# A change to a kernel

A Trainium2 kernel in Tile for eight cores. Each change is traced through the code before it is run; then its result is given, and at the end why.

## The inputs

From the reference program:

~~~python
kernel_name = 'mk_xattn_ffn_d1_seqx_r2_272f84'
~~~

The reference program's inputs, by name, type and shape, before any split over the cores:

~~~text
x: bfloat16 [2, 1024, 2048]
ctx_4096: bfloat16 [2, 2048, 2048]
L0_xattn_x1_scale: bfloat16 [1]
L0_xattn_x1_zp: bfloat16 [1]
L0_xattn_x2_scale: bfloat16 [1]
L0_xattn_x2_zp: bfloat16 [1]
L0_ffn_W_base: bfloat16 [2048, 2048]
L0_ffn_b_base: bfloat16 [2048]
L0_ffn_W_router: bfloat16 [8, 2048]
L0_ffn_lora_A: bfloat16 [8, 16, 2048]
L0_ffn_lora_B: bfloat16 [8, 2048, 16]
~~~

## The kernel

This version passes the check below.

~~~python
from contextlib import ExitStack
import concourse.bass as bass
import concourse.tile as tile
from concourse import mybir
from concourse.masks import make_identity
from concourse.libnrt import PhysicalAddress, get_dma_mask_from_physical, logical_to_physical_core_id
BF = mybir.dt.bfloat16
FP16 = mybir.dt.float16
F32 = mybir.dt.float32
U32 = mybir.dt.uint32
OP = mybir.AluOpType
AF = mybir.ActivationFunctionType
ET = mybir.EngineType
def input_shard_spec():
    return {
        "x": ("core_a", ("core_b", "hbm"), None),
        "ctx_4096": ("core_a", None, None),
        "L0_ffn_lora_A": (None, None, ("core_a", "core_b", "hbm")),
        "L0_ffn_W_router": (None, ("core_a", "core_b", "hbm")),
    }
def kernel(tc, ins, outs):
    nc = tc.nc
    x = ins["x"][:].flatten_outer_dims()
    ctx = ins["ctx_4096"][:].flatten_outer_dims()
    W = ins["L0_ffn_W_base"][:]
    bvec = ins["L0_ffn_b_base"][:]
    Wr = ins["L0_ffn_W_router"][:]
    lA = ins["L0_ffn_lora_A"][:].rearrange("e r d -> (e r) d")
    lB = ins["L0_ffn_lora_B"][:]
    out = outs[0][:].flatten_outer_dims()
    outv = out.rearrange("(r t p) d -> t p r d", r=8, t=2)
    NK = 16
    groups = [list(range(8))]
    def after(a, b):
        tc.add_manual_dep(
            a.ins,
            b.ins.name,
            mybir.DependencyInfo(mybir.DependencyClass.Sync, mybir.DependencyReason.DATA),
            reason="order",
        )
    with (
        tc.sbuf_pool(name="big", bufs=1) as big,
        tc.sbuf_pool(name="sm", bufs=1) as sm,
        tc.psum_pool(name="ps", bufs=8) as psp,
        tc.manual_schedule(engines={ET.PE, ET.DVE, ET.Activation, ET.Pool, ET.SP}),
    ):
        xs = [sm.tile([128, 2048], BF, name=f"xs{t}") for t in range(2)]
        qs = sm.tile([128, 4], BF, name="qs")
        qn = ("L0_xattn_x1_scale", "L0_xattn_x2_scale", "L0_xattn_x1_zp", "L0_xattn_x2_zp")
        for c in range(4):
            (nc.scalar if c % 2 else nc.sync).dma_start(
                out=xs[0][:, 512 * c : 512 * c + 512], in_=x[0:128, 512 * c : 512 * c + 512]
            )
        def load_q(i, eng):
            eng.dma_start(out=qs[:, i : i + 1], in_=ins[qn[i]][:].partition_broadcast(128))
        load_q(0, nc.gpsimd)
        load_q(1, nc.gpsimd)
        load_q(2, nc.scalar)
        ctxs = [big.tile([128, 2, 2048], BF, name=f"ctx{p}") for p in range(8)]
        ctx_loads = []
        def load_ctx(k):
            ctx_loads.append(nc.sync.dma_start(out=ctxs[k // 2][:, k % 2, :], in_=ctx[128 * k : 128 * k + 128, :]))
        load_ctx(0)
        load_q(3, nc.sync)
        nc.sync.dma_start(out=xs[1][:], in_=x[128:256, :])
        pid = nc.sync.partition_id()
        Wn = big.tile([128, 2, 2048], BF, name="Wn")
        def load_w(ob):
            n = 32 if ob else 64
            for i in range(128 // n):
                nc.sync.dma_start(
                    out=Wn[n * i : n * i + n, ob, :], in_=W[bass.ds(pid * n + 1024 * ob + 8 * n * i, n), :]
                )
        lBn = sm.tile([128, 2, 8, 16], BF, name="lBn")
        lAn = sm.tile([128, 256], BF, name="lAn")
        Wrn = sm.tile([8, 256], BF, name="Wrn")
        load_ctx(1)
        load_w(0)
        load_w(1)
        load_ctx(2)
        load_ctx(3)
        lb = [(0, 0), (0, 1), (1, 0), (1, 1), (1, 2), (1, 3)]
        for k in range(4, 10):
            load_ctx(k)
            ob, i = lb[k - 4]
            n = 32 if ob else 64
            nc.sync.dma_start(
                out=lBn[n * i : n * i + n, ob],
                in_=lB[:, bass.ds(pid * n + 1024 * ob + 8 * n * i, n), :].rearrange("e o r -> o e r"),
            )
        nc.sync.dma_start(out=lAn[:], in_=lA)
        nc.sync.dma_start(out=Wrn[:], in_=Wr)
        for k in range(10, NK):
            load_ctx(k)
        bias = sm.tile([128, 2048], BF, name="bias")
        bias_loads = []
        def load_bias(c0, c1):
            bias_loads.append(nc.sync.dma_start(out=bias[:, c0:c1], in_=bvec[c0:c1].partition_broadcast(128)))
        load_bias(512, 2048)
        identb = sm.tile([128, 128], BF, name="identb")
        ident16 = sm.tile([128, 128], FP16, name="ident16")
        iota8 = sm.tile([128, 8], F32, name="iota8")
        mhalf = sm.tile([128, 1], F32, name="mhalf")
        sh = sm.tile([128, 4], F32, name="sh")
        st1 = sm.tile([128, 21], F32, name="st1b")
        warm = sm.tile([128, 1], F32, name="warm")
        nc.gpsimd.memset(mhalf[:], -0.5)
        nc.scalar.activation(warm[:], mhalf[:], AF.Identity, bias=mhalf[:], scale=1.0)
        make_identity(nc, ident16[:])
        nc.gpsimd.tensor_copy(identb[:], ident16[:])
        nc.gpsimd.memset(st1[:, 18:19], 512.0)
        for e in range(8):
            nc.gpsimd.memset(iota8[:, e : e + 1], float(e))
        sc = sm.tile([128, 4], F32, name="sc")
        inv = sm.tile([128, 2], F32, name="inv")
        zo = sm.tile([128, 2], F32, name="zo")
        nzo = sm.tile([128, 2], F32, name="nzo")
        s12 = sm.tile([128, 1], F32, name="s12")
        nsz = sm.tile([128, 1], F32, name="nsz")
        ssq = sm.tile([128, 1], F32, name="ssq")
        def scalars():
            nc.vector.tensor_copy(sc[:, 0:2], qs[:, 0:2])
            nc.vector.tensor_scalar(zo[:, 0:1], qs[:, 2:3], 1024.0, None, OP.add)
            nc.vector.reciprocal(inv[:], sc[:, 0:2])
            nc.vector.tensor_scalar(zo[:, 1:2], qs[:, 3:4], 1024.0, None, OP.add)
            nc.vector.tensor_scalar(nzo[:], zo[:], -1.0, None, OP.mult)
            nc.vector.tensor_tensor(s12[:], sc[:, 0:1], sc[:, 1:2], OP.mult)
            nc.vector.tensor_tensor(nsz[:], s12[:], nzo[:, 1:2], OP.mult)
        xqT = [sm.tile([128, NK, 128], FP16, name=f"xqT{t}") for t in range(2)]
        x1 = [sm.tile([128, 2048], F32, name=f"x1_{t}") for t in range(2)]
        xq = [sm.tile([128, 2048], FP16, name=f"xq{t}") for t in range(2)]
        st = [sm.tile([128, 4, 6], F32, name=f"st{t}") for t in range(4)]
        mv = [sm.tile([128, 2], F32, name=f"mv{t}") for t in range(4)]
        ve = [sm.tile([128, 1], F32, name=f"ve{t}") for t in range(4)]
        rs = [sm.tile([128, 1], F32, name=f"rs{t}") for t in range(4)]
        nm = [sm.tile([128, 1], F32, name=f"nm{t}") for t in range(4)]
        B = [sm.tile([128, 1], F32, name=f"B{t}") for t in range(2)]
        def x_bn(t, c):
            dst = st1[:, 6 * c : 6 * c + 6] if t else st[0][:, c, :]
            nc.vector.bn_stats(dst, xs[t][:, 512 * c : 512 * c + 512])
        def x1_part_act():
            src = xs[1][:, 1536:2048]
            junk = x1[1][:, 0:512]
            nc.scalar.activation(sh[:, 0:1], src[:, 0:1], AF.Identity, scale=-1.0)
            nc.scalar.activation(junk, src, AF.Identity, bias=sh[:, 0:1], scale=1.0, accum_out=sh[:, 1:2])
            nc.scalar.activation(junk, src, AF.Square, bias=sh[:, 0:1], scale=1.0, accum_out=sh[:, 2:3])
        def x1_part_stats():
            nc.vector.scalar_tensor_tensor(sh[:, 3:4], sh[:, 1:2], 1.0 / 512, sh[:, 1:2], OP.mult, OP.mult)
            nc.vector.scalar_tensor_tensor(st1[:, 19:20], sh[:, 1:2], 1.0 / 512, sh[:, 0:1], OP.mult, OP.subtract)
            nc.vector.tensor_tensor(st1[:, 20:21], sh[:, 2:3], sh[:, 3:4], OP.subtract)
        def rstd(i):
            nc.vector.bn_aggr(mv[i][:], st1[:] if i == 1 else st[i][:])
            if i < 2:
                nc.vector.tensor_scalar(ve[i][:], mv[i][:, 1:2], 1e-5, ssq[:], OP.add, OP.mult)
            else:
                nc.vector.tensor_scalar(ve[i][:], mv[i][:, 1:2], 1e-5, None, OP.add)
            nc.gpsimd.tensor_tensor(rs[i][:], ve[i][:], mhalf[:], OP.pow)
        def x_b(t):
            nc.vector.scalar_tensor_tensor(B[t][:], mv[t][:, 0:1], rs[t][:], zo[:, 0:1], OP.mult, OP.subtract)
        def x_q(t, k0, n):
            sl = slice(128 * k0, 128 * (k0 + n))
            nc.vector.tensor_scalar(xq[t][:, sl], xs[t][:, sl], rs[t][:], B[t][:], OP.mult, OP.subtract)
            nc.vector.tensor_scalar(xq[t][:, sl], xq[t][:, sl], 1024.0, 1279.0, OP.max, OP.min)
        def tr(src, k0, n):
            pt = psp.tile([128, n, 128], FP16, name="ps", tag="ps")
            for k in range(n):
                nc.tensor.transpose(pt[:, k, :], src[:, 128 * (k0 + k) : 128 * (k0 + k) + 128], ident16[:])
            return pt
        def x_ev(t, k0, n, pt, eng="a"):
            if eng == "v":
                nc.vector.tensor_scalar(xqT[t][:, k0 : k0 + n, :], pt[:], nzo[:, 0:1], None, OP.add)
                return
            nc.scalar.activation(xqT[t][:, k0 : k0 + n, :], pt[:], AF.Identity, bias=nzo[:, 0:1], scale=1.0)
        def x_tr(t, k0, n, eng="a"):
            x_ev(t, k0, n, tr(xq[t], k0, n), eng)
        rsum = [sm.tile([128, 1], F32, name=f"rsum{t}") for t in range(2)]
        corr = [sm.tile([128, 1], F32, name=f"corr{t}") for t in range(2)]
        def xc_rowsum(t):
            nc.scalar.activation(
                x1[t][:].bitcast(FP16)[:, 0:2048], xq[t][:], AF.Identity, bias=nzo[:, 0:1], scale=1.0, accum_out=rsum[t][:]
            )
        def xc_add(t):
            nc.vector.tensor_tensor(corr[t][:], rsum[t][:], nsz[:], OP.mult)
            nc.vector.tensor_scalar(x1[t][:], xs[t][:], corr[t][:], None, OP.add)
        WTm = big.tile([128, 4, 17, 64], BF, name="WTm")
        ATm = sm.tile([128, 2, 136], BF, name="ATm")
        WTa = [big.tile([128, 8, 17 * 64], BF, name=f"WTa{j}") for j in range(4)]
        ATa = sm.tile([128, 8, 2 * 136], BF, name="ATa")
        def w_tr(ob, gs=(0, 1)):
            pts = []
            for g in gs:
                pt = psp.tile([128, 8, 2, 64], BF, name="ps", tag="ps")
                for kk in range(8):
                    k = 8 * g + kk
                    nc.tensor.transpose(
                        pt[:, kk].rearrange("p j i -> p (j i)"), Wn[:, ob, 128 * k : 128 * k + 128], identb[:]
                    )
                pts.append(pt)
            return pts
        def w_ev(ob, g, pt):
            nc.scalar.copy(
                WTm[:, 2 * ob : 2 * ob + 2, 8 * g : 8 * g + 8, :].rearrange("p j k i -> p k j i"), pt[:]
            )
        def prep_lora():
            pt = psp.tile([128, 1024], BF, name="ps", tag="ps")
            for ob in range(2):
                nc.tensor.transpose(
                    pt[:, 128 * ob : 128 * ob + 128], lBn[:, ob].rearrange("p e r -> p (e r)"), identb[:]
                )
            for kk in range(2):
                nc.tensor.transpose(pt[:, 256 + 128 * kk : 384 + 128 * kk], lAn[:, 128 * kk : 128 * kk + 128], identb[:])
                nc.tensor.transpose(
                    pt[:, 512 + 8 * kk : 520 + 8 * kk], Wrn[:, 128 * kk : 128 * kk + 128], identb[0:8, 0:8]
                )
            nc.scalar.copy(WTm[:, :, 16, :], pt[:, 0:256].rearrange("p (j i) -> p j i", j=4))
            nc.scalar.copy(ATm[:, :, 0:128], pt[:, 256:512].rearrange("p (k e) -> p k e", k=2))
            nc.scalar.copy(ATm[:, :, 128:136], pt[:, 512:528].rearrange("p (k e) -> p k e", k=2))
        def cq(k):
            src = ctxs[k // 2][:, k % 2, :]
            return src, src.bitcast(FP16)
        def cq1(k, eng):
            src, q = cq(k)
            for e, sl in eng:
                if e == "a":
                    nc.scalar.activation(q[:, sl], src[:, sl], AF.Identity, bias=zo[:, 1:2], scale=inv[:, 1:2])
                elif e == "p":
                    nc.gpsimd.tensor_scalar(q[:, sl], src[:, sl], inv[:, 1:2], zo[:, 1:2], OP.mult, OP.add)
                else:
                    nc.vector.tensor_scalar(q[:, sl], src[:, sl], inv[:, 1:2], zo[:, 1:2], OP.mult, OP.add)
        lo, hi, al = slice(0, 1024), slice(1024, 2048), slice(0, 2048)
        def cq2(k, sl=al):
            _, q = cq(k)
            nc.vector.tensor_scalar(q[:, sl], q[:, sl], 1024.0, 1279.0, OP.max, OP.min)
        pat = [[], []]
        def mm(t, k, c):
            nc.tensor.matmul(
                pat[t][c][:],
                xqT[t][:, k, :],
                cq(k)[1][:, 512 * c : 512 * c + 512],
                start=(k == 0),
                stop=(k == NK - 1),
            )
        def attn(t, k):
            for c in range(4 - t):
                if k == 0:
                    pat[t].append(psp.tile([128, 512], F32, name="ps", tag="ps"))
                mm(t, k, c)
        pw = psp.tile([128, 512], F32, name="ps", tag="ps")
        def warm_pe(n):
            for i in range(n):
                nc.tensor.matmul(pw[:], xs[0][:, 1024:1152], xs[0][:, 1024:1536], start=True, stop=True)
        warm_pe(8)
        x_bn(0, 0)
        x_bn(0, 1)
        x_bn(0, 2)
        x_bn(0, 3)
        nc.vector.tensor_tensor(ssq[:], qs[:, 0:1], qs[:, 0:1], OP.mult)
        rstd(0)
        scalars()
        cq1(0, [("a", lo), ("p", hi)])
        x_b(0)
        x_q(0, 0, 4)
        p0 = tr(xq[0], 0, 1)
        p1 = tr(xq[0], 1, 3)
        cq2(0, lo)
        x_ev(0, 0, 1, p0, "v")
        x1_part_act()
        x_ev(0, 1, 3, p1)
        cq2(0, hi)
        attn(0, 0)
        x_bn(1, 0)
        x_bn(1, 1)
        x1_part_stats()
        x_bn(1, 2)
        cq1(1, [("a", lo), ("p", hi)])
        w0 = w_tr(0)
        w_ev(0, 0, w0[0])
        w_ev(0, 1, w0[1])
        rstd(1)
        cq2(1, lo)
        cq2(1, hi)
        attn(0, 1)
        x_b(1)
        x_q(1, 0, 4)
        p0 = tr(xq[1], 0, 1)
        x_ev(1, 0, 1, p0, "v")
        p1 = tr(xq[1], 1, 3)
        w10 = w_tr(1, [0])
        x_ev(1, 1, 3, p1)
        x_q(0, 4, 4)
        cq1(2, [("v", al)])
        cq2(2)
        cq1(3, [("v", al)])
        cq2(3)
        w_ev(1, 0, w10[0])
        attn(1, 0)
        attn(1, 1)
        x_tr(0, 4, 4)
        def quant(g, second=(("a", al),)):
            cq1(g, [("p", al)])
            cq1(g + 1, second)
            cq2(g)
            cq1(g + 2, [("v", al)])
            cq2(g + 1)
            cq2(g + 2)
        attn(0, 2)
        w11 = w_tr(1, [1])
        w_ev(1, 1, w11[0])
        attn(1, 2)
        x_q(1, 4, 4)
        x_q(0, 8, 8)
        attn(0, 3)
        p14 = tr(xq[1], 4, 4)
        x_ev(1, 4, 4, p14)
        attn(1, 3)
        quant(4, [("p", hi), ("a", lo)])
        stack = ExitStack()
        cc = stack.enter_context(
            tc.collective(replica_groups=groups, shared_outs=[ATa[:], *[w[:] for w in WTa]], sems=5)
        )
        attn(0, 4)
        attn(1, 4)
        x_tr(0, 8, 8)
        x_q(1, 8, 8)
        quant(7)
        attn(0, 5)
        attn(0, 6)
        x_tr(1, 8, 8)
        attn(1, 5)
        xc_rowsum(0)
        quant(10)
        xc_rowsum(1)
        xc_add(0)
        def bdiff(j, a, b):
            n = 64 if j < 2 else 32
            u, v = WTm[:, j, 8 * a : 8 * a + 8, 0:n], WTm[:, j, 8 * b : 8 * b + 8, 0:n]
            nc.gpsimd.tensor_tensor(u, u, v, OP.subtract)
        bdiff(1, 0, 1)
        k1 = 6
        for k in range(7, 13):
            while k1 < 0.75 * k + 0.1:
                attn(1, k1)
                k1 += 1
            attn(0, k)
            if k == 9:
                prep_lora()
                quant(13)
                xc_add(1)
        if True:
            for i, (dst, src) in enumerate(
                [(WTa[1][:], WTm[:, 1].rearrange("p k i -> p (k i)"))]
                + [(ATa[:], ATm[:].rearrange("p a b -> p (a b)"))]
                + [(WTa[j][:], WTm[:, j].rearrange("p k i -> p (k i)")) for j in (2, 3, 0)]
            ):
                if i >= 2:
                    bdiff(*((2, 1, 0), (3, 0, 1), (0, 1, 0))[i - 2])
                inc = cc.remote_dma_broadcast_einops(dst, src, remote_sem=cc.sems[i], repeat="R p f -> S p R f")
                if i == 0:
                    after(cc.last_trigger, ctx_loads[11])
                if i == 4:
                    load_bias(0, 512)
                    for b in bias_loads[1:]:
                        after(b, cc.last_trigger)
                cc.wait_inc(cc.sems[i], inc, acquire=[dst])
            stack.close()
        xfT = [sm.tile([128, NK, 128], FP16, name=f"xfT{t}", tag=f"xqT{t}") for t in range(2)]
        xf = [sm.tile([128, 2048], FP16, name=f"xf{t}", tag=f"xs{t}") for t in range(2)]
        hwT = [sm.tile([128, 128], BF, name=f"hwT{t}") for t in range(2)]
        def ln2_ev(t, c):
            sl = slice(512 * c, 512 * c + 512)
            nc.vector.scalar_tensor_tensor(x1[t][:, sl], pat[t][c][:], s12[:], x1[t][:, sl], OP.mult, OP.add)
            nc.vector.bn_stats(st[2 + t][:, c, :], x1[t][:, sl])
        def ln2_xf(t):
            rstd(2 + t)
            nc.vector.scalar_tensor_tensor(nm[2 + t][:], mv[2 + t][:, 0:1], -1.0, rs[2 + t][:], OP.mult, OP.mult)
            nc.vector.tensor_scalar(xf[t][:, 0:1024], x1[t][:, 0:1024], rs[2 + t][:], nm[2 + t][:], OP.mult, OP.add)
            nc.scalar.activation(
                xf[t][:, 1024:2048], x1[t][:, 1024:2048], AF.Identity, bias=nm[2 + t][:], scale=rs[2 + t][:]
            )
        def ln2_tr(t, h):
            pt = tr(xf[t], 8 * h, 8)
            if h == 0:
                nc.vector.tensor_copy(xfT[t][:, 0:8, :], pt[:])
            else:
                nc.scalar.copy(xfT[t][:, 8:16, :], pt[:])
        def addbias(t, j=None):
            sl = slice(0, 2048) if j is None else slice(512 * j, 512 * j + 512)
            nc.gpsimd.tensor_tensor(x1[t][:, sl], x1[t][:, sl], bias[:, sl], OP.add)
        ph = [None, None]
        def lora_h(t, ks):
            if 0 in ks:
                ph[t] = psp.tile([128, 136], F32, name="ps", tag="ps")
            for k in ks:
                nc.tensor.matmul(
                    ph[t][:],
                    xfT[t][:, k, :],
                    ATa[:, k // 2, 136 * (k % 2) : 136 * (k % 2) + 136],
                    start=(k == 0),
                    stop=(k == NK - 1),
                )
        def small(n, t, shape, dt=F32):
            return sm.tile(shape, dt, name=f"{n}_{t}")
        hw = [sm.tile([128, 8, 16], BF, name=f"hw{t}") for t in range(2)]
        def router(t, mid=None):
            lg = small("lg", t, [128, 8])
            nc.vector.tensor_copy(lg[:], ph[t][:, 128:136])
            mx = small("mx", t, [128, 8])
            nc.vector.max(mx[:], lg[:])
            ix = small("ix", t, [128, 8], U32)
            d = small("d", t, [128, 1])
            nc.vector.tensor_tensor(d[:], mx[:, 1:2], mx[:, 0:1], OP.subtract)
            e = small("e", t, [128, 1])
            nc.scalar.activation(e[:], d[:], AF.Exp)
            nc.vector.max_index(ix[:], mx[:], lg[:])
            ixf = small("ixf", t, [128, 2])
            nc.vector.tensor_copy(ixf[:], ix[:, 0:2])
            den = small("den", t, [128, 1])
            nc.vector.tensor_scalar(den[:], e[:], 1.0, 0.5, OP.add, OP.mult)
            p0 = small("p0", t, [128, 1])
            nc.vector.reciprocal(p0[:], den[:])
            p1 = small("p1", t, [128, 1])
            nc.vector.tensor_tensor(p1[:], p0[:], e[:], OP.mult)
            if mid:
                mid()
            w0 = small("w0", t, [128, 8])
            nc.vector.tensor_scalar(w0[:], iota8[:], ixf[:, 0:1], p0[:], OP.is_equal, OP.mult)
            w1 = small("w1", t, [128, 8])
            nc.vector.tensor_scalar(w1[:], iota8[:], ixf[:, 1:2], p1[:], OP.is_equal, OP.mult)
            w = small("ws", t, [128, 8])
            nc.vector.tensor_tensor(w[:], w0[:], w1[:], OP.add)
            nc.vector.tensor_tensor(
                hw[t][:],
                ph[t][:, 0:128].rearrange("p (e r) -> p e r", e=8),
                w[:].unsqueeze(2).to_broadcast([128, 8, 16]),
                OP.mult,
            )
        def hw_t(t):
            pt = psp.tile([128, 128], BF, name="ps", tag="ps")
            nc.tensor.transpose(pt[:], hw[t][:].rearrange("p e r -> p (e r)"), identb[:])
            nc.scalar.copy(hwT[t][:], pt[:])
        osb = [sm.tile([128, 2048], BF, name=f"osb{t}", tag=f"xq{t}") for t in range(2)]
        comb = [sm.tile([128, 8, 128], FP16, name="comb0")[:]]
        lo8, hi8 = slice(0, 8), slice(8, 16)
        def acomb(eng, i, a, b, op):
            eng.tensor_tensor(comb[i], xfT[a[0]][:, a[1], :], xfT[b[0]][:, b[1], :], op)
        def wcols(j, k0, n, u=None):
            v = WTa[j][:, :, 64 * k0 : 64 * (k0 + n)]
            if u is None:
                return v
            return v.rearrange("p r (k i) -> p r k i", i=64)[:, :, :, 32 * u : 32 * u + 32]
        def bcomb(eng, dst, a, u=None, k0=0, n=8):
            n = 1 if dst[1] == 2 else n
            o = wcols(dst[0], 8 * dst[1] + k0, n, u)
            eng.tensor_tensor(o, o, wcols(a[0], 8 * a[1] + k0, n, u), OP.add)
        def bank(u=None):
            return psp.tile([128, 512 if u is None else 256], F32, name="ps", tag="ps")
        def wk(j, k, u):
            c = 64 * k if u is None else 64 * k + 32 * u
            return WTa[j][:, :, c : c + (64 if u is None else 32)]
        def prod(ps, lhs, k0, j, h, u=None, ks=range(8), start=True, stop=False):
            for k in ks:
                nc.tensor.matmul(
                    ps[:], lhs[:, k0 + k, :], wk(j, 8 * h + k, u), start=start and k == 0, stop=stop and k == 7
                )
        def lora(ps, t, j, u=None):
            nc.tensor.matmul(ps[:], hwT[t][:], wk(j, 16, u), start=False, stop=True)
        def cols(j, u=None, h=None):
            c, w = (512 * j, 512) if u is None else (512 * j + 256 * u, 256)
            return slice(c, c + w) if h is None else slice(c + 256 * h, c + 256 * h + 256)
        def upd(t, j, src, op, u=None):
            v = x1[t][:, cols(j, u)]
            nc.vector.tensor_tensor(v, v, src[:], op)
        def padd(t, j, src, u=None):
            v = x1[t][:, cols(j, u)]
            nc.gpsimd.tensor_tensor(v, v, src, OP.add)
        def outp(ps, t, j, u=None, h=None):
            sl = cols(j, u, h)
            src = ps[:] if h is None else ps[:, 256 * h : 256 * h + 256]
            nc.vector.tensor_tensor(osb[t][:, sl], src, x1[t][:, sl], OP.add)
        order = [(0, 1280, 256), (0, 512, 512), (0, 1536, 512), (1, 1024, 256)]
        order += [(1, 0, 256), (1, 256, 256), (0, 0, 256), (0, 256, 256), (1, 512, 256), (1, 768, 256)]
        order += [(1, 1280, 256), (0, 1024, 256), (1, 1536, 256), (1, 1792, 256)]
        flat = [c[:].rearrange("p a b -> p (a b)") for c in ctxs]
        recv = []
        n512, room = 0, 4096 * sum(w == 512 for _, _, w in order)
        for t, o, w in order:
            at = room if w == 256 else 4096 * n512
            recv.append(flat[at // 4096][:, at % 4096 : at % 4096 + 8 * w].rearrange("p (r f) -> p r f", r=8))
            if w == 256:
                room += 2048
            else:
                n512 += 1
        def send(cc, i):
            t, o, w = order[i]
            mine = osb[t][:, o : o + w]
            total = 3 * 16 + 4 * 8
            for arm in tc.SwitchCoreId([ET.Pool, ET.SP], n=256):
                rank = arm.logical % 8
                if rank:
                    dst = logical_to_physical_core_id(arm.logical - rank, arm.node_id_4)
                    mask = get_dma_mask_from_physical(arm.pa.phys, dst)
                    pd = PhysicalAddress.from_phys(dst, node_id=arm.node_id_4)
                    cc.remote_dma(
                        recv[i][:, rank, :],
                        mine,
                        remote_sem=cc.sems[i],
                        pid=pd.pnc,
                        routing_id=pd.rid,
                        dma_engine_mask=mask,
                    )
                else:
                    if i == 0:
                        cc.wait_entry_barrier(synchronizes=[recv[0]])
                    own = {0: (1, 0), 1: ()}.get(i, (i,))
                    for t_, o_, w_ in [order[n] for n in own]:
                        nc.sync.dma_start(
                            out=outv[t_][:, 0, o_ : o_ + w_], in_=osb[t_][:, o_ : o_ + w_]
                        )
                    cc.wait_inc(cc.sems[i], total, acquire=[recv[i]])
                    nc.sync.dma_start(out=outv[t][:, 1:8, o : o + w], in_=recv[i][:, 1:8, :])
        def halves(ps, t, j, i):
            for h in range(2):
                outp(ps, t, j, h=h)
                send(cc, i + h)
        while k1 < 12:
            attn(1, k1)
            k1 += 1
        for c in range(4):
            for k in range(13, 16):
                mm(0, k, c)
            ln2_ev(0, c)
        ln2_xf(0)
        while k1 < 13:
            attn(1, k1)
            k1 += 1
        for c in range(3):
            for k in range(13, 16):
                mm(1, k, c)
        pat[1].append(psp.tile([128, 512], F32, name="ps", tag="ps"))
        for k in range(NK):
            mm(1, k, 3)
            if k == 9:
                ln2_tr(0, 0)
            if k == 12:
                ln2_tr(0, 1)
        pool, dve = nc.gpsimd, nc.vector
        acomb(pool, 0, (0, lo8), (0, hi8), OP.add)
        lora_h(0, range(16))
        m3 = bank()
        prod(m3, xfT[0], 0, 1, 0, stop=True)
        for c in range(4):
            ln2_ev(1, c)
        for j in (1, 2, 3):
            addbias(0, j)
        router(0)
        ln2_xf(1)
        upd(0, 1, m3, OP.add)
        upd(1, 1, m3, OP.add)
        m5 = bank()
        prod(m5, comb[0], 0, 1, 1)
        g2 = bank(1)
        prod(g2, xfT[0], 0, 2, 0, 1)
        prod(g2, xfT[0], 8, 2, 1, 1, start=False)
        hw_t(0)
        g3 = bank(1)
        prod(g3, xfT[0], 0, 3, 0, 1)
        prod(g3, xfT[0], 8, 3, 1, 1, start=False)
        p1 = tr(xf[1], 8, 8)
        nc.scalar.copy(xfT[1][:, 8:16, :], p1[:])
        lora(m5, 0, 1)
        p0 = tr(xf[1], 0, 8)
        nc.scalar.copy(xfT[1][:, 0:8, :], p0[:])
        lora(g2, 0, 2, 1)
        lora(g3, 0, 3, 1)
        n3 = bank(0)
        prod(n3, xfT[0], 0, 3, 0, 0, stop=True)
        for t in range(2):
            cc2 = sm.tile([128, 2, 8, 128], FP16, name=f"comb12_{t}", tag=f"xs{t}")
            comb += [cc2[:, 0], cc2[:, 1]]
        outp(m5, 0, 1)
        outp(g2, 0, 2, 1)
        outp(g3, 0, 3, 1)
        upd(0, 0, m5, OP.subtract)
        acomb(dve, 1, (1, lo8), (1, hi8), OP.add)
        upd(0, 3, n3, OP.add, 0)
        lora_h(1, range(16))
        n5 = bank(0)
        prod(n5, comb[0], 0, 3, 1, 0)
        lora(n5, 0, 3, 0)
        addbias(1, 2)
        addbias(1, 1)
        acomb(pool, 4, (0, hi8), (1, hi8), OP.subtract)
        stack = ExitStack()
        cc = stack.enter_context(tc.collective(replica_groups=groups, shared_outs=recv, sems=len(order)))
        send(cc, 0)
        acomb(pool, 3, (1, lo8), (0, lo8), OP.subtract)
        send(cc, 1)
        snaps = big.tile([128, 2, 768], F32, name="snap", tag="Wn")
        snap, snap1 = snaps[:, 0, 0:512], snaps[:, 1, 0:512]
        nap, nap1 = snaps[:, 0, 512:768], snaps[:, 1, 512:768]
        n4 = bank(0)
        prod(n4, xfT[1], 8, 2, 1, 0, stop=True)
        def n5_out():
            outp(n5, 0, 3, 0)
        router(1, n5_out)
        nc.scalar.copy(nap, n4[:])
        addbias(1, 0)
        padd(1, 2, nap, 0)
        upd(1, 3, n3, OP.add, 0)
        upd(0, 2, n5, OP.subtract, 0)
        acomb(dve, 2, (0, lo8), (1, hi8), OP.add)
        send(cc, 2)
        padd(0, 2, nap, 0)
        addbias(0, 0)
        n2 = bank(0)
        prod(n2, comb[1], 0, 2, 0, 0)
        m4 = bank()
        prod(m4, xfT[1], 8, 0, 1, ks=range(4))
        hw_t(1)
        prod(m4, xfT[1], 8, 0, 1, ks=range(4, 8), stop=True)
        nc.scalar.copy(snap, m4[:])
        lora(n2, 1, 2, 0)
        bcomb(dve, (1, 1), (0, 0))
        m2 = bank()
        prod(m2, comb[1], 0, 0, 0)
        lora(m2, 1, 0)
        outp(n2, 1, 2, 0)
        padd(1, 0, snap)
        send(cc, 3)
        padd(0, 0, snap)
        bcomb(dve, (0, 1), (1, 1))
        halves(m2, 1, 0, 4)
        bcomb(dve, (1, 2), (0, 2))
        bcomb(dve, (3, 2), (2, 2), 0)
        bcomb(dve, (1, 0), (1, 1))
        m1 = bank()
        prod(m1, comb[2], 0, 1, 1, stop=True)
        nc.scalar.copy(snap1, m1[:])
        padd(0, 0, snap1)
        padd(1, 1, snap1)
        upd(1, 3, n2, OP.subtract, 0)
        for h in range(2):
            m7 = bank(0)
            for k in range(8):
                nc.tensor.matmul(
                    m7[:], comb[4][:, k, :], wk(0, 8 + k, None)[:, 4 * h : 4 * h + 4], start=k == 0, stop=False
                )
            nc.tensor.matmul(m7[:], hwT[0][:], wk(1, 16, None)[:, 4 * h : 4 * h + 4], start=False, stop=True)
            sl = slice(256 * h, 256 * h + 256)
            dve.tensor_tensor(osb[0][:, sl], m7[:], x1[0][:, sl], OP.add)
            send(cc, 6 + h)
        upd(1, 1, m2, OP.subtract)
        bcomb(dve, (3, 1), (2, 0), 0, 0, 4)
        addbias(1, 3)
        m6 = bank()
        prod(m6, comb[3], 0, 1, 0)
        lora(m6, 1, 1)
        halves(m6, 1, 1, 8)
        bcomb(dve, (3, 1), (2, 0), 0, 4, 4)
        f2 = bank(1)
        prod(f2, xfT[1], 0, 2, 0, 1)
        prod(f2, xfT[1], 8, 2, 1, 1, start=False)
        lora(f2, 1, 2, 1)
        bcomb(dve, (2, 1), (3, 1), 0)
        outp(f2, 1, 2, 1)
        send(cc, 10)
        bcomb(dve, (3, 0), (3, 1), 0)
        n1 = bank(0)
        prod(n1, comb[2], 0, 3, 1, 0, stop=True)
        nc.scalar.copy(nap1, n1[:])
        padd(0, 2, nap1, 0)
        padd(1, 3, nap1, 0)
        n7 = bank(0)
        prod(n7, comb[4], 0, 2, 1, 0)
        lora(n7, 0, 3, 0)
        outp(n7, 0, 2, 0)
        send(cc, 11)
        n6 = bank(0)
        prod(n6, comb[3], 0, 3, 0, 0)
        lora(n6, 1, 3, 0)
        outp(n6, 1, 3, 0)
        send(cc, 12)
        f3 = bank(1)
        prod(f3, xfT[1], 0, 3, 0, 1)
        prod(f3, xfT[1], 8, 3, 1, 1, start=False)
        lora(f3, 1, 3, 1)
        outp(f3, 1, 3, 1)
        send(cc, 13)
        stack.close()
~~~

## The check

Each version is built for the chip and then run in the instruction-level simulator with its race detector on. The run must end, and the outputs must be finite and agree with the reference within bounds. A version can fail by a data race, a semaphore race, a deadlock, NaN or inf, wrong values, a read of memory that it has not written, or a refusal by the build. The simulator fills memory that was never written with NaN and refuses most reads of bytes that still belong to an earlier tile. Tile gives a tile its slot at its first write; tiles of one tag take their slots in the order in which the code first writes them, while other ready work may be reordered; a deadlock over slots is found when the kernel is built. The race detector takes semaphore waits and drains, with what follows from them, as order. Queue order serves between TensorE's matmuls and transposes, except in the row-tile case below; on another engine it does not order a compute instruction's write after an earlier compute instruction's read, whatever the distance. It also counts as data races, when nothing orders them, two engines on one PSUM bank and 32-partition quadrant, reads included; two matmuls from different row tiles of one tiling mode into one bank and quadrant; and two Pool instructions in which different Q7 cores both read or both write the same 16 partitions, the cores being counted from each operand's start partition. A wait on an engine's compute instruction covers its earlier compute instructions. Most reads of SBUF or PSUM bytes last written under another tensor's name are refused, padding included.

## Change 1, to the kernel above

~~~diff
--- before.py
+++ after.py
@@ -282,38 +282,40 @@
         attn(0, 1)
         x_b(1)
         x_q(1, 0, 4)
+        w10 = w_tr(1, [0])
         p0 = tr(xq[1], 0, 1)
         x_ev(1, 0, 1, p0, "v")
         p1 = tr(xq[1], 1, 3)
-        w10 = w_tr(1, [0])
         x_ev(1, 1, 3, p1)
+        w11 = w_tr(1, [1])
         x_q(0, 4, 4)
-        cq1(2, [("v", al)])
-        cq2(2)
+        cq1(2, [("v", lo), ("p", hi)])
+        cq2(2, lo)
+        cq2(2, hi)
         cq1(3, [("v", al)])
         cq2(3)
         w_ev(1, 0, w10[0])
+        w_ev(1, 1, w11[0])
         attn(1, 0)
         attn(1, 1)
-        x_tr(0, 4, 4)
-        def quant(g, second=(("a", al),)):
-            cq1(g, [("p", al)])
+        def quant(g, second=(("a", al),), one=(("p", al),)):
+            cq1(g, one)
+            if g == 4:
+                x_ev(1, 4, 4, p14)
             cq1(g + 1, second)
             cq2(g)
             cq1(g + 2, [("v", al)])
             cq2(g + 1)
             cq2(g + 2)
         attn(0, 2)
-        w11 = w_tr(1, [1])
-        w_ev(1, 1, w11[0])
+        x_tr(0, 4, 4)
         attn(1, 2)
         x_q(1, 4, 4)
         x_q(0, 8, 8)
         attn(0, 3)
         p14 = tr(xq[1], 4, 4)
-        x_ev(1, 4, 4, p14)
         attn(1, 3)
-        quant(4, [("p", hi), ("a", lo)])
+        quant(4, [("p", hi), ("a", lo)], [("p", lo), ("a", hi)])
         stack = ExitStack()
         cc = stack.enter_context(
             tc.collective(replica_groups=groups, shared_outs=[ATa[:], *[w[:] for w in WTa]], sems=5)
~~~

### Trace

1. The hunks in order.
- `w10 = w_tr(1, [0])` moves ahead of `p0 = tr(xq[1], 0, 1)`: PSUM tag "ps", reading `Wn[:,1,0:1024]`.
- `w11 = w_tr(1, [1])` moves up to just after `x_ev(1, 1, 3, p1)`, reading `Wn[:,1,1024:2048]`.
- Chunk 2's `cq1` splits into DVE `lo` and Pool `hi`, and `cq2(2)` into two halves: buffer `ctxs[1][:,0,:]`.
- `w_ev(1, 1, w11[0])` moves ahead of `attn(1, 0)`, writing `WTm[:,2:4,8:16,:]`.
- `x_tr(0, 4, 4)` moves behind `attn(0, 2)`: one "ps" tile, and `xqT[0][:,4:8]`.
- `quant` gains `one`, and for g == 4 it holds `x_ev(1, 4, 4, p14)`, which left its old place: `xqT[1][:,4:8]`.
- `quant(4, ...)` makes chunk 4 with Pool `lo` and ACT `hi`.

2. PSUM slots before the changed part. There are 8 slots of one bank each. `pw` takes one and has only its 8 warm matmuls. `p0` and `p1` of tile 0 are read by `x_ev(0,0,1,p0,"v")` and `x_ev(0,1,3,p1)`. `attn(0,0)` takes 4 for `pat[0]`, held until `ln2_ev(0, c)`. `w0` takes 2, read by `w_ev(0,0,...)` and `w_ev(0,1,...)`. At the first hunk 4 are held for long. The other 4 are free, or become free from instructions already in the code.

3. New order of first writes: w10, p0, p1, w11, then three `pat[1]` tiles. After w11 the count is at most 4 + 4 = 8 slots. `attn(1, 0)` appends three tiles, so three of {w10, p0, p1, w11} must be released first. Can those releases depend on `attn(1, 0)`, which would close a cycle?
- p0: DVE `x_ev(1, 0, 1, p0, "v")` waits on one transpose and on `nzo`.
- p1: ACT `x_ev(1, 1, 3, p1)`.
- w10 and w11: ACT `w_ev(1, 0, w10[0])` and `w_ev(1, 1, w11[0])`, both ahead of `attn(1, 0)` in the code.

ACT's queue there is w_ev(0,0), w_ev(0,1), x_ev(p1), w_ev(1,0), w_ev(1,1). Each waits only for transposes that stand before `attn(1,0)` on the PE queue. There is no cycle. Had `w_ev(1, 1, ...)` stayed in its old place, three of the four would still have come free.

4. After `attn(1,0)`, 4 + 3 = 7 are held and one slot serves everything else. The sequence is as follows.
- `x_tr(0,4,4)` takes it and its own ACT `x_ev` releases it.
- `p14 = tr(xq[1], 4, 4)` takes it, and the release is now inside `quant(4)`.
- The next taker is `x_tr(0, 8, 8)`, after `attn(0, 4)` and `attn(1, 4)`.

Between p14 and its release, does any PE instruction take a slot? `attn(1, 3)` does not, since k != 0. In ACT order, `x_ev(...p14)` follows `cq1(4)`'s ACT `hi`, which needs only ctx load 4, `inv` and `zo`. The SP loads carry no wait on compute: ctx loads go to fresh tiles. The release comes, and `x_tr(0,8,8)` follows it.

5. `attn(1, 4)` reads `xqT[1][:,4,:]`. The writer is `x_ev(1,4,4,p14)` in `quant(4)`, called before `attn(0,4)` and `attn(1,4)`. The read follows in code, so Tile records it as a read after a write. `attn(1,3)` reads only index 3, written by `x_ev(1,1,3,p1)`.

6. Is `xqT[0]` ready for each reader now that `x_tr(0,4,4)` is later? `attn(0,2)` reads index 2 and `attn(0,3)` index 3, both from `x_ev(0,1,3,p1)`. Index 4 is first read by `attn(0,4)`, well past the moved call. The source `xq[0][:,512:1024]` comes from `x_q(0,4,4)`, and `x_q(0,8,8)` writes columns 1024 to 2047 only. The order holds.

7. The name `p14`: `quant` is defined before `p14 = tr(...)` is assigned. Both are in `kernel`, so `p14` is a closure cell read at call time. The first call, `quant(4, ...)`, comes after the assignment. `quant(7)`, `quant(10)` and `quant(13)` skip the branch and use the default `one=(("p", al),)`, the old behaviour. No later code rebinds `p14`.

8. Chunk 2. DVE converts bytes of columns 0:1024 in place and Pool those of 1024:2048. Both dtypes are 2 bytes wide, so the halves are disjoint. `cq2(2, hi)` on DVE reads what Pool wrote, an edge across engines that Tile tracks.
- Pool operands: `src`, `inv[:,1:2]` and `zo[:,1:2]`, all SBUF, the same form as `cq1(1)`'s Pool half.
- Pool neighbours: the `pow` of `rstd(1)` ahead, which waits on DVE's `ve[1]`, issued earlier on DVE; `cq1(4)` `lo` behind.

Could DVE wait on Pool while Pool waits on a later DVE instruction? Pool's inputs from DVE here come from `scalars()` and `rstd(1)`, all earlier than `cq2(2, hi)`. No loop forms. Every operand starts at partition 0, so each Q7 core keeps its own 16 partitions.

9. Chunk 4. Pool `lo` and ACT `hi` cover 0:1024 and 1024:2048 with no gap. `cq2(4)` over `al` reads both and gets an edge from each. Chunk 5 keeps `hi` on Pool and `lo` on ACT, also whole. The values are the same scale and offset rounded to fp16 near 1024, as Pool and ACT already do for chunks 0 and 1. ACT applies scale and bias as one fused multiply-add with a single rounding, as the Trainium skill states under "ScalarE: Activation LUTs", while Pool has two ops. A difference at a tie is tiny, and both forms already serve other chunks.

10. `Wn` and `WTm`. `load_w(1)` writes `Wn[:,1,:]` in four pieces of 32 partitions, before either transpose in the code, so the earlier reads are defined. `w_ev(1,1)` writes k 8 to 15 of j 2 and 3. Its readers are `bdiff(2,...)`, `bdiff(3,...)` and the broadcasts, all much later. `prep_lora` writes index 16 only. `snaps` reuses the slot of "Wn" much later, still behind the transposes.

11. Bank conflicts. Each "ps" tile has its own 2 KiB bank: w10 and w11 are 8*2*64*2 = 2048 bytes, p1 is 768 and p14 1024. The DVE read of p0 and the PE write of p1 are on different banks. When `pat[1]` reuses a bank, its first matmul waits for the evacuation. That matmul has `start=(k == 0)`, which on "PSUM — Partial Sum Buffer" of the Trainium skill clears bits in its own bank only, so the open `pat[0]` sums are untouched.

12. The collective still opens after `quant(4)`, and its semaphores, shared buffers and `after(...)` edges are unchanged. `p14` is evacuated before it opens. SBUF tiles do not grow.

13. Weighing. No fault was found. The riskiest item is the longer life of `p14` in the only free slot, closed by `x_ev(1, 4, 4, p14)` standing in `quant(4)` before `x_tr(0, 8, 8)` and waiting on nothing behind it. Second is the full 8-slot point at w11, closed by the four evacuations ahead of `attn(1, 0)`. The forecast is that the version passes.

Verdict before the run: it passes the check (chance of passing: 92 in 100).

### Result

The version passed the check.

## Why change 1 passed

A near version deadlocked:

~~~text
concourse.bass_interp.DeadlockException: Deadlock detected!
Tile ps_366 (needed by I-367, InstMatmult from kernel.py::167) is waiting for a slot of tag 'ps' (without tag= or offset=, a tile's tag is its name) of pool 'ps' (bufs=8); all of that tag's slots are held by ps_274, ps_276, ps_278, ps_280, ps_339, ps_357, ps_359, ps_361.
If the tiles on a line above must be live at the same time, raise bufs= for their tag or give some of them another tag.
Core 0, ins I-368, InstMatmult from kernel.py::167 deadlocked waiting for instruction I-367, InstMatmult from kernel.py::167 to start in instruction I-368
[cut]
~~~

From that version to this one:

~~~diff
--- before.py
+++ after.py
@@ -296,7 +296,7 @@
         cq2(3)
         w_ev(1, 0, w10[0])
+        w_ev(1, 1, w11[0])
         attn(1, 0)
         attn(1, 1)
-        x_tr(0, 4, 4)
         def quant(g, second=(("a", al),), one=(("p", al),)):
             cq1(g, one)
@@ -309,5 +309,5 @@
             cq2(g + 2)
         attn(0, 2)
-        w_ev(1, 1, w11[0])
+        x_tr(0, 4, 4)
         attn(1, 2)
         x_q(1, 4, 4)
~~~

The tight place is tag `ps` around `attn(1, 0)`. The four `pat[0]` banks stay held until `ln2_ev`, and `attn(1, 0)` adds three, so seven of eight are taken. One slot is left, and `x_tr(0, 4, 4)` needs it, so `w11` must have been evacuated by then. Here `w_ev(1, 1, w11[0])` stands before `attn(1, 0)` in the code, ahead of the `x_ev` of `x_tr(0, 4, 4)` on the ACT queue, and waits only for earlier transposes. `x_tr(0, 4, 4)` comes after `attn(0, 2)`, behind that copy.

The near version called `x_tr(0, 4, 4)` after `attn(1, 1)` and `w_ev(1, 1, w11[0])` only after `attn(0, 2)`. Its message lists eight holders: four `pat[0]` tiles, `w11` (ps_339) and three `pat[1]` tiles, and ps_366 is the tile of `x_tr(0, 4, 4)`. Counting tiles and instructions in code order with one counter gives these names: eight transposes and nine further instructions stand between ps_339 and ps_357, and one matmul of `attn(1, 0)` and three of `attn(1, 1)` between ps_361 and ps_366. Its first transpose waits for w11's slot. The copy that would free the slot is queued on ACT behind the `x_ev` of `x_tr(0, 4, 4)`, which waits for that transpose: a cycle.

The deciding rule is that a tile's last reader must not be queued behind work that needs its slot. It comes from the code's manual order and the message. Either move alone would put the copy ahead of that `x_ev`; that is not run.

On a chip. No chip run of this version is shown, and a pass in the simulator leaves that open.

The trace in hindsight. The forecast was right. Steps 3 and 4 decided it: step 3 puts both copies of `w10` and `w11` ahead of `attn(1, 0)`, and step 4 counts 4 + 3 = 7 held, with one slot for everything else. The recount gives the same numbers. Step 3's remark that three of four would come free with the copy in its old place is true for `attn(1, 0)`, but stops before `x_tr(0, 4, 4)`, which needs the fourth. The pass settles step 8's cross-engine wait on chunk 2, step 9's tie rounding within the check's bounds, and the later release of `p14`. No step rested on left-out lines.

To carry over. When PSUM transposes or their evacuations move under a manual schedule, count the held slots at each new tile and check that the copy freeing the last one is not queued behind a copy of the tile that waits for it.
